# A change to a kernel

A Trainium2 kernel in raw Bass. Each change is traced through the code before it is run; then its result is given, and at the end why.

## The inputs

The reference program's inputs, by name, type and shape:

~~~text
L0_attn_x: float32 [16, 256, 128]
L0_attn_W_qkv: float32 [128, 384]
L0_attn_ln_gamma: float32 [8]
L0_attn_ln_beta: float32 [8]
L0_attn_W_proj: float32 [128, 128]
L0_attn_b_proj: float32 [128]
L0_ffn_Wqkv: float32 [6, 128, 3072]
L0_ffn_q_scale: float32 [6, 64]
L0_ffn_k_scale: float32 [6, 64]
L0_ffn_Wo: float32 [6, 1024, 128]
L0_ffn_ln_g: float32 [6, 128]
L0_ffn_ln_b: float32 [6, 128]
L0_ffn_W1: float32 [6, 128, 682]
L0_ffn_b1: float32 [6, 682]
L0_ffn_W2: float32 [6, 341, 128]
L0_ffn_b2: float32 [6, 128]
~~~

## The kernel

This version passes the check below. Parts that the changes do not touch are left out, as marked.

~~~python
import numpy as np
import concourse.bass as bass
from concourse import mybir
from contextlib import ExitStack
F32 = mybir.dt.float32
F32R = mybir.dt.float32r
I32 = mybir.dt.int32
ALU = mybir.AluOpType
ACT = mybir.ActivationFunctionType
AX = mybir.AxisListType
P = 128
SEQS, LEN, DM = 16, 256, 128
TOKENS = SEQS * LEN
BLOCKS = LEN // P
TILES = TOKENS // P
W1N, H1, DH1 = 64, 16, 8
DEPTH, HEADS, DH, WIN = 6, 16, 64, 32
INNER = HEADS * DH
PAIRS = HEADS // 2
UNIT = 512
KEYS = 2 * WIN
RING = 4
NBLOCKS = SEQS * BLOCKS
NORMS = 2 * HEADS + BLOCKS
QK_SCALE = 8.0
LN_EPS = 1e-5
HID = int(DM * 4 * 2 / 3)
HTILE = [(0, 128), (128, 128), (256, HID - 256)]
DRAIN = 12
NEG = 3.0e38
LN_IN_SCALE = 65536.0
HALF_LOG = 5.545177444479562
# ... lines 33 to 40 left out
    scale = (base[None, :].astype(np.float32) ** power[:, None]).astype(np.float32)
    scale = np.concatenate([scale, scale], -1)
# ... lines 43 to 48 left out
    seen = (i % WIN <= j) & (j <= i % WIN + WIN)
    first = seen & ((i >= 2 * WIN) | (j >= WIN))
# ... lines 51 to 55 left out
def build(nc, x_in, w_first, wqkv, wo, qkscale, fw1, fw2, vectors, c_rot, c_small, out):
    ctx = ExitStack()
    with ctx:
        def sb(name, shape, dt=F32):
            return ctx.enter_context(nc.sbuf_tensor(name, shape, dt))
        def sem(name):
            return ctx.enter_context(nc.semaphore(name))
        X1 = sb("X1", [P, TILES, DM])
        x1_kept = nc.dram_tensor("x1_kept", (P, TILES * DM), F32, kind="Internal").ap()
        xT = sb("xT", [P, TOKENS])
        rot = sb("rot", [P, 4, BLOCKS, DH])
        MW = BLOCKS * 2 * KEYS
# ... lines 68 to 85 left out
        tab = sb("tab", [P, 2, 4, BLOCKS, DH])
        xs_h = sb("xs_h", [P, 2, LEN], F32R)
        xs_l = sb("xs_l", [P, 2, LEN], F32R)
        sq = sb("sq", [P, 2, INNER])
        ts = sb("ts", [P, 2, INNER])
        qk = sb("qk", [P, 2, 2, INNER])
        ss = sb("ss", [P, NORMS])
        rn0 = sb("rn0", [P, NORMS])
        rnt = sb("rnt", [P, NORMS])
        rn = sb("rn", [P, 2, NORMS])
        qT = sb("qT", [P, PAIRS, 4, 2 * WIN])
        flat_x1 = X1[:, :, :].rearrange("p t c -> p (t c)")
        KT = PAIRS * (WIN + LEN)
        kT = flat_x1[:, 0:KT].rearrange("p (a k) -> p a k", a=PAIRS)
        oT = flat_x1[:, KT:KT + INNER].rearrange("p (a q) -> p a q", a=PAIRS)
        hid = flat_x1[:, KT + INNER:KT + INNER + 3 * LEN].rearrange("p (c q) -> p c q", c=3)
        VA = sb("VA", [P, RING, INNER])
        VB = sb("VB", [P, RING, INNER])
# ... lines 104 to 107 left out
        PT = sb("PT", [P, PAIRS, P])
        xf = sb("xf", [P, 2, LEN])
        f_st = sb("f_st", [P, BLOCKS, 6])
        f_mv = sb("f_mv", [P, BLOCKS, 2])
        f_tok = sb("f_tok", [P, 2, BLOCKS, DM])
# ... lines 113 to 117 left out
        PA0, PA1, PB, PC = (ctx.enter_context(nc.psum_tensor(f"pair{i}", [P, 1024], F32)) for i in range(4))
        banks = [x[:, k * 512:(k + 1) * 512] for x in (PA0, PA1, PB, PC) for k in range(2)]
        STEP = {
# ... lines 121 to 125 left out
        PER_SEQ = {
# ... lines 127 to 129 left out
        LOADS = ("wq_loaded", "qks_loaded", "wo_loaded", "fw1_loaded", "w2_loaded", "g_loaded", "b1_loaded", "b2_loaded")
        PARTS = ("wq_high", "wq_low_q", "wq_low_k", "wq_low_v", "tabled", "w1_high", "w1_ready")
        ONCE = ("x1_stored", "x1_back", "w_loaded", "c_loaded", "rot_loaded", "x_in0", "x_in1", "x_in2", "x_in3", "w_summed", "w_meant", "w_centred", "v_zeroed", "v_cleared")
        FIRST = {
# ... lines 134 to 136 left out
            "a_exp": 1, "a_pT_done": 1, "a_pT_kept": 1, "a_pv_done": 1, "a_inverse": 1, "a_divided": 1, "a_oT_done": 1,
            "a_oT_kept": 1, "a_y_done": 1, "a_resid": 1, "a_stats2": 1, "a_aggr2": 1, "a_z": 1, "a_zT_done": 1, "a_zT_kept": 1,
        }
        S = {n: sem(n) for n in (*STEP, *PER_SEQ, *LOADS, *PARTS, *ONCE, *FIRST, "xf0", "xf1", "vb0", "vb1", "vb2", "vb3", "phase",
                                 "stored", "opened", "o_t", "o_sum", "zeroed",
                                 "cleared", "waited")}
        def apart(e):
            e.sem_inc(S["waited"], 1)
        def give_ahead(e):
            e.sem_inc(S["phase"], PHASE_AHEAD)
            e.sem_inc(S["x_done"], SEQS)
        ENGINES = 4
        PHASE_AHEAD = ENGINES + 1
        def meet(e, number):
            e.drain().then_inc(S["phase"], 1)
            e.wait_ge(S["phase"], number * ENGINES + PHASE_AHEAD)
            apart(e)
        wq_high = (wq_h[:, :], wq_h2[:, :])
        wq_low = (wq_l[:, :], wq_l2[:, :])
        X1_RING = INNER // LEN
        def x1_again(q):
            at = q % X1_RING * LEN
            return wq_raw[:, at:at + LEN].rearrange("p (b c) -> p b c", c=DM)
        def out_rows(q):
            return xT[:, q * LEN:(q + 1) * LEN].rearrange("p (b c) -> p b c", c=DM)
# ... lines 162 to 166 left out
        flat = lambda x: (x.rearrange("p a b c -> p (a b c)") if len(x.shape) == 4
                          else x.rearrange("p a b -> p (a b)"))
        vec_half = sb("vec_half", [P, 1])
        def bc(ap, n, inner):
            return ap.rearrange("p (n o) -> p n o", o=1).broadcast_to([P, n, inner])
        def rep(ap, n, inner):
            return ap.rearrange("p (o d) -> p o d", o=1).broadcast_to([P, n, inner])
        def h3(ap, d):
            return ap.rearrange("p (n d) -> p n d", d=d)
        V_ = nc.vector
        T_ = nc.tensor
        A_ = nc.scalar
        G_ = nc.gpsimd
        def mm(out, lhsT, rhs, start=True, stop=True, **k):
            return T_.matmul(out, lhsT, rhs, start=start, stop=stop, **k)
        def tr(out, in_, idn=None):
            return T_.transpose(out, in_, ident if idn is None else idn)
        HALF1 = H1 // 2
        WIDE1 = H1 * W1N
        NV = DH1 + 1
        NN = 2 * H1 + 2
        V_RING = 6
# ... lines 189 to 198 left out
        kx1 = flat(sq[:, :, :]).rearrange("p (r c) -> p r c", r=2)
        sx1 = Sx[:, :, :, :, :].rearrange("p r a w k -> p r (a w k)")
        pT1 = flat(PT[:, :, :])
        st = flat(qk[:, :, :, :])
        ss1, var1, ln1, y1, nt1 = st[:, 0:2 * H1], st[:, 40:40 + NN], st[:, 80:80 + NN], st[:, 120:120 + NN], st[:, 160:160 + NN]
        rn1 = st[:, 200:280].rearrange("p (r c) -> p r c", r=2)
        mv1 = st[:, 280:288].rearrange("p (r k c) -> p r k c", r=2, k=2)
        st6, st6b = st[:, 288:294], st[:, 296:302]
        mx1, rden1 = st[:, 304:304 + H1], st[:, 320:320 + H1]
        B_S, B_PT, B_IN, B_OUT = PB, PA1, banks[6], banks[7]
# ... lines 209 to 211 left out
        def qkv_b(i):
            return banks[i % 2]
        def nth(name, i, k=None):
            return FIRST[name] * i + (FIRST[name] if k is None else k)
        def tile(i):
            return 0 <= i < TILES
        def norm(s):
            return 0 <= s < TILES + 8
        def first_stage(e, step):
            for s in range(-1, TILES + 9):
                step(e, s)
        def prepare(dve):
            V_.memset(st[:, 0:336], 1.0)
            V_.memset(v1[:, :, :, :], 0.0).then_inc(S["v_zeroed"], 1)
            dve.wait_ge(S["v_zeroed"], 1)
            ones = v1[:, :, :, :].rearrange("p r w (n d) -> p r w n d", d=2 * NV)
            for r in range(V_RING):
                V_.memset(ones[0:W1N, r, :, :, DH1], 1.0)
                last = V_.memset(ones[W1N:P, r, :, :, NV + DH1], 1.0)
            last.then_inc(S["v_cleared"], 1)
            dve.wait_ge(S["w_loaded"], 16)
            V_.tensor_reduce(w_mean, h3(w_qkv[:, 0:2 * P], DH1), axis=AX.X, op=ALU.add).then_inc(S["w_summed"], 1)
            dve.wait_ge(S["w_summed"], 1)
            V_.tensor_scalar(w_mean, w_mean, 1.0 / DH1, None, ALU.mult).then_inc(S["w_meant"], 1)
            dve.wait_ge(S["w_meant"], 1)
            V_.tensor_tensor(h3(wc, DH1), h3(w_qkv[:, 0:2 * P], DH1), bc(w_mean, 2 * H1, DH1), ALU.subtract).then_inc(S["w_centred"], 1)
            dve.wait_ge(S["v_cleared"], 1)
# ... lines 239 to 245 left out
                V_.tensor_tensor(X1[:, i, :], y_b, X1[:, i, :], ALU.add).then_inc(S["a_resid"], 1)
# ... lines 247 to 510 left out
            def __init__(self, e, turn, last=False):
                self.e, self.turn, self.last, self.known = e, turn, last, {}
            def at(self, t):
                self.t = t
                return self
            def times(self, n):
                if isinstance(self.turn, int):
                    return self.turn * n
                if n not in self.known:
                    self.known[n] = self.e.snap(self.turn * n)
                return self.known[n]
            def has(self, back):
                return 0 <= self.t - back and not (self.last and self.t - back >= NBLOCKS)
            def seq(self, ago):
                q, rest = divmod(self.t - ago, BLOCKS)
                return None if rest or q < 0 or (self.last and q >= SEQS) else q
            def norms(self, back):
                return 0 <= self.t - back and not (self.last and self.t - back > NBLOCKS + 4)
            def columns(self, back):
                at = (self.t - back) % NBLOCKS * P
                return slice(at, at + P)
        def tokens(q):
            at = q % SEQS * LEN
            return slice(at, at + LEN)
        def blocks(pl, name, back, k):
            per = STEP[name]
            return pl.times(NBLOCKS * per) + ((pl.t - back) * per + k)
        def seqs(pl, name, q, k):
            per = PER_SEQ[name]
            return pl.times(SEQS * per) + (q * per + k)
        def layers(pl, per, ahead, k):
            return pl.times(per) + (ahead * per + k)
        def shifted_rows(pl, back):
            per = 16 * (2 if (pl.t - back) % BLOCKS else 1)
            return pl.times(NBLOCKS // RING * per) + ((pl.t - back) // RING + 1) * per
        def steps(e, step):
            pl = Place(e, 0)
            for t in range(DRAIN):
                step(e, pl.at(t))
            for turn in range(DEPTH):
                pl = Place(e, turn, turn == DEPTH - 1)
                for t in range(DRAIN, DRAIN + NBLOCKS):
                    step(e, pl.at(t))
        def project(layer, pair, high, low, first):
            w_high, w_low = wq_high[layer % 2], wq_low[layer % 2]
            for u in range(2):
                cols = slice(first + u * UNIT, first + (u + 1) * UNIT)
                out = pair[:, u * UNIT:(u + 1) * UNIT]
                mm(out, high, w_high[:, cols], True, False)
                mm(out, low, w_high[:, cols], False, False)
                last = mm(out, high, w_low[:, cols], False, True)
            return last
        def projections(t):
            return (PA0, PA1) if t % 2 == 0 else (PA1, PA0)
        SLOT = BLOCKS * P
        def feed_banks(t):
            other = projections(t)[1]
            return other[:, 0:UNIT], other[:, UNIT:2 * UNIT], PC[:, UNIT:2 * UNIT]
        def step_pe(e, pl):
# ... lines 570 to 574 left out
            if pl.has(0):
                if b == 0:
                    e.wait_ge(S["xs_ready"], seqs(pl, "xs_ready", t // BLOCKS, 2))
                s = (t // BLOCKS) % 2
                high, low = (x[:, s, b * P:(b + 1) * P] for x in (xs_h, xs_l))
# ... lines 580 to 603 left out
            if pl.has(0):
                if pl.has(1):
                    e.wait_ge(S["v_kept"], blocks(pl, "v_kept", 1, 1))
                if fresh:
                    e.wait_ge(S["wq_low_k"], layers(pl, 2, t // NBLOCKS, 2))
                project(layer, other, high, low, INNER).then_inc(S["k_done"], 1)
            if pl.has(1):
                e.wait_ge(S["scaled"], blocks(pl, "scaled", 1, 1))
                if pl.has(3):
                    e.wait_ge(S["pT_kept"], blocks(pl, "pT_kept", 3, 1))
                for a in range(PAIRS):
                    last = tr(PC[:, a * P:(a + 1) * P], qk[:, then, 0, a * P:(a + 1) * P])
                last.then_inc(S["qkT_done"], 1)
            if pl.has(3):
# ... lines 618 to 702 left out
            if q is not None:
                e.wait_ge(S[f"xf{q % 2}"], pl.times(SEQS // 2 * 32) + (q // 2 + 1) * 32)
                if pl.has(1):
                    e.wait_ge(S["qkT_kept"], blocks(pl, "qkT_kept", 1, 2))
# ... lines 707 to 711 left out
            if pl.has(1):
                bb = (t - 1) % BLOCKS
                if t == 1:
                    for u in range(2):
                        last = mm(PB[:, u * UNIT:(u + 1) * UNIT], xs_h[:, 0, 0:P], wq_h[:, 0:UNIT])
                    last.then_inc(S["opened"], 1)
                e.wait_ge(S["masked"], blocks(pl, "masked", 1, 1))
                e.wait_ge(S["qkT_kept"], blocks(pl, "qkT_kept", 1, 2))
# ... lines 720 to 728 left out
            if pl.has(3):
# ... lines 730 to 734 left out
                if (t - 3) % NBLOCKS == 0:
                    e.wait_ge(S["wo_loaded"], layers(pl, 16, (t - 3) // NBLOCKS, 16))
                for a in range(PAIRS):
                    last = mm(PC[:, 0:P], wo_sb[:, a, :], oT[:, a, :], a == 0, a == PAIRS - 1)
                last.then_inc(S["y_done"], 1)
        def step_act(e, pl):
            t, r, b, now = pl.t, pl.t % RING, pl.t % BLOCKS, pl.t % 2
            one, other = projections(t)
            bank0, bank1, bank2 = feed_banks(t)
            if pl.has(0):
                e.wait_ge(S["q_done"], blocks(pl, "q_done", 0, 1))
                if pl.has(1):
                    e.wait_ge(S["summed"], blocks(pl, "summed", 1, 1))
                A_.activation(sq[:, 0, :], one[:, :], ACT.Square).then_inc(S["squared"], 1)
            if pl.has(3):
                e.wait_ge(S["pT_done"], blocks(pl, "pT_done", 3, 1))
                A_.activation(PT[:, :, :].rearrange("p a q -> p (a q)"), PC[:, :], ACT.Copy).then_inc(S["pT_kept"], 1)
            if pl.has(2):
                e.wait_ge(S["shifted"], blocks(pl, "shifted", 2, 1))
                rows = Sx[:, now, :, :, :].rearrange("p a w k -> p (a w k)")
                A_.activation(rows, rows, ACT.Exp).then_inc(S["exp_done"], 1)
            if pl.has(0):
                e.wait_ge(S["k_done"], blocks(pl, "k_done", 0, 1))
# ... lines 758 to 772 left out
            if pl.has(3):
                e.wait_ge(S["av_done"], blocks(pl, "av_done", 3, 1))
                A_.activation(oT[:, :, :].rearrange("p a (h q) -> p h a q", h=2),
                              PB[:, :].rearrange("p (h a q) -> p h a q", h=2, a=PAIRS), ACT.Copy).then_inc(S["o_kept"], 1)
            if pl.has(0):
                e.wait_ge(S["v_done"], blocks(pl, "v_done", 0, 1))
                if pl.has(4):
                    e.wait_ge(S["av_done"], blocks(pl, "av_done", 4, 1))
                if pl.has(3):
                    e.wait_ge(S[f"vb{(r + 1) % RING}"], shifted_rows(pl, 3))
                A_.activation(VA[:, r, :], one[:, :], ACT.Copy).then_inc(S["v_kept"], 1)
            if pl.has(1):
                e.wait_ge(S["qkT_done"], blocks(pl, "qkT_done", 1, 2))
                bb = (t - 1) % BLOCKS
                A_.activation(kT[:, :, WIN + bb * P:WIN + (bb + 1) * P], h3(PC[:, :], P), ACT.Copy).then_inc(S["qkT_kept"], 1)
            q = pl.seq(9)
            if q is not None:
                e.wait_ge(S["turned_back"], seqs(pl, "turned_back", q, 1))
# ... lines 791 to 796 left out
                A_.activation(f_h[:, :], bank1[:, 0:LEN], ACT.Identity, scale=vec_g[:, 0:1],
                              bias=vec_g[:, 1:2]).then_inc(S["x_kept"], 1)
            q = pl.seq(10)
            if q is not None:
# ... lines 801 to 805 left out
                for c, (lo, size) in enumerate(HTILE):
                    e.wait_ge(S["w1_done"], seqs(pl, "w1_done", q, c + 1))
                    A_.activation(hid[0:size, c, :], (bank0, bank1, bank2)[c][0:size, 0:LEN], ACT.Gelu,
                                  bias=vec_b1[0:size, 3 + c:4 + c]).then_inc(S["gelu_done"], 1)
                A_.preload_act_table_set("natural_log_exp_and_others")
            if pl.norms(0):
                e.wait_ge(S["guarded"], blocks(pl, "guarded", 0, 1))
                if pl.norms(1):
                    e.wait_ge(S["normed"], blocks(pl, "normed", 1, 1))
                A_.activation(rnt[:, :], ss[:, :], ACT.Ln, scale=LN_IN_SCALE).then_inc(S["ln_done"], 1)
                e.wait_ge(S["ln_done"], blocks(pl, "ln_done", 0, 1))
                A_.activation(rn0[:, :], rnt[:, :], ACT.Exp, scale=-0.5, bias=vec_half[:, 0:1]).then_inc(S["seeded"], 1)
            q = pl.seq(7)
            if q is not None:
                e.wait_ge(S["normed"], blocks(pl, "normed", 1, 1))
                if q:
                    e.wait_ge(S["turned_back"], seqs(pl, "turned_back", q - 1, 1))
# ... lines 823 to 827 left out
            if q is not None:
                e.wait_ge(S["v_done"], blocks(pl, "v_done", 0, 1))
                round_x(e, pl, q)
            if not pl.last and t in ROUNDED_AT:
# ... lines 832 to 838 left out
        LOADED_AT = (12, 19, 25)
        ROUNDED_AT = (15, 21, 27)
        LOW_AT = (16, 18, 22, 24, 28, 30)
        TABLES_AT = (14, 20)
        def round_projection(layer, k):
            part = slice(k * INNER, (k + 1) * INNER)
            A_.activation(wq_high[layer % 2][:, part], wq_raw[:, :], ACT.Copy).then_inc(S["wq_high"], 1)
        def round_x(e, pl, q):
            e.wait_ge(S["x_done"], seqs(pl, "x_done", q, 1))
            at = q % SEQS * LEN
            A_.activation(xs_h[0:64, q % 2, :], xT[0:64, at:at + LEN], ACT.Copy).then_inc(S["xs_hi"], 1)
            A_.activation(xs_h[64:P, q % 2, 1:LEN], xT[64:P, at:at + LEN - 1], ACT.Copy).then_inc(S["xs_hi"], 1)
        def rest_of_x(e, pl, q):
            e.wait_ge(S["xs_hi"], seqs(pl, "xs_hi", q, 2))
            at = q % SEQS * LEN
            G_.tensor_tensor(xs_l[0:64, q % 2, :], xT[0:64, at:at + LEN], xs_h[0:64, q % 2, :].bitcast(F32),
                             ALU.subtract).then_inc(S["xs_ready"], 1)
            G_.tensor_tensor(xs_l[64:P, q % 2, 1:LEN], xT[64:P, at:at + LEN - 1],
                             xs_h[64:P, q % 2, 1:LEN].bitcast(F32), ALU.subtract).then_inc(S["xs_ready"], 1)
        def tables(e, pl, ahead, i):
            e.wait_ge(S["qks_loaded"], layers(pl, 16, ahead, 16))
            to = tab[:, (pl.turn + ahead) % 2, :, :, :]
            swapped = (qks[:, i, :].rearrange("p (o a c) -> p o a c", o=1, a=2)[:, :, ::-1, :]
                       .broadcast_to([P, BLOCKS, 2, DH // 2]))
            G_.tensor_tensor(to[:, 2 * i, :, :], rot[:, 2 * i, :, :], rep(qks[:, i, :], BLOCKS, DH),
                             ALU.mult).then_inc(S["tabled"], 1)
            G_.tensor_tensor(to[:, 2 * i + 1, :, :].rearrange("p b (a c) -> p b a c", a=2),
                             rot[:, 2 * i + 1, :, :].rearrange("p b (a c) -> p b a c", a=2), swapped,
                             ALU.mult).then_inc(S["tabled"], 1)
        def rest_of_projection(e, pl, ahead, k, half):
            layer = pl.turn + ahead
            part = slice(k * INNER + half * UNIT, k * INNER + (half + 1) * UNIT)
            e.wait_ge(S["wq_high"], layers(pl, 3, ahead, k + 1))
            G_.tensor_tensor(wq_low[layer % 2][:, part], wq_raw[:, half * UNIT:(half + 1) * UNIT], wq_high[layer % 2][:, part].bitcast(F32),
                             ALU.subtract).then_inc(S["wq_low_" + "qkv"[k]], 1)
        def step_dve(e, pl):
            t, b, now = pl.t, pl.t % BLOCKS, pl.t % 2
            one, other = projections(t)
            bank0, bank1, bank2 = feed_banks(t)
            halves = dict(a=2, c=DH // 2)
            factors = tab[:, (pl.turn + t // NBLOCKS) % 2, :, :, :]
            def rotate(kind, source):
                V_.tensor_tensor(h3(qk[:, now, kind, :], DH), h3(source[:, :], DH), rep(factors[:, 2 * kind, b, :], HEADS, DH), ALU.mult)
                swapped = source[:, :].rearrange("p (h a c) -> p h a c", **halves)[:, :, ::-1, :]
                sines = (factors[:, 2 * kind + 1, b, :].rearrange("p (o a c) -> p o a c", o=1, a=2)
                         .broadcast_to([P, HEADS, 2, DH // 2]))
                V_.tensor_tensor(ts[:, kind, :].rearrange("p (h a c) -> p h a c", **halves), swapped, sines,
                                 ALU.mult).then_inc(S["rotated"], 1)
            def square_sums(kind):
                V_.tensor_reduce(ss[:, kind * HEADS:(kind + 1) * HEADS], h3(sq[:, kind, :], DH), axis=AX.X,
                                 op=ALU.add).then_inc(S["summed"], 1)
            def write_mask(back):
                if not pl.has(back):
                    return
                if pl.has(back + 2):
                    e.wait_ge(S["o_kept"], blocks(pl, "o_kept", back + 2, 1))
                elif not pl.has(back + 1):
                    e.wait_ge(S["opened"], 1)
                else:
                    e.wait_ge(S["shifted"], blocks(pl, "shifted", back + 1, 1))
                bb = (t - back) % BLOCKS
                V_.tensor_copy(h3(PB[:, :], P), rep(mask[:, bb * P:(bb + 1) * P], PAIRS, P)).then_inc(S["masked"], 1)
            def update_x():
                if pl.has(4):
                    e.wait_ge(S["y_done"], blocks(pl, "y_done", 4, 1))
                    V_.tensor_tensor(xT[:, pl.columns(4)], PC[:, 0:P], xT[:, pl.columns(4)], ALU.add).then_inc(S["x_updated"], 1)
# ... lines 905 to 909 left out
            if pl.has(2):
# ... lines 911 to 913 left out
                V_.tensor_tensor(Sx[:, now, :, :, :].rearrange("p a w k -> p (a w) k"), h3(PB[:, :], KEYS),
                                 bc(mx[:, now, :], HEADS, KEYS), ALU.subtract).then_inc(S["shifted"], 1)
            if b == 1:
                update_x()
            if pl.has(0):
                if t % NBLOCKS == 0:
                    e.wait_ge(S["tabled"], layers(pl, 4, t // NBLOCKS, 4))
                e.wait_ge(S["squared"], blocks(pl, "squared", 0, 1))
                if pl.has(2):
                    e.wait_ge(S["qkT_done"], blocks(pl, "qkT_done", 2, 2))
                if pl.has(1):
                    e.wait_ge(S["added"], blocks(pl, "added", 1, 1))
                rotate(0, one)
                if pl.has(1):
                    e.wait_ge(S["newton"], blocks(pl, "newton", 1, 1))
                square_sums(0)
                e.wait_ge(S["squared"], blocks(pl, "squared", 0, 2))
                if pl.has(1):
                    e.wait_ge(S["added"], blocks(pl, "added", 1, 2))
                rotate(1, other)
                write_mask(1)
                square_sums(1)
            else:
                write_mask(1)
            if pl.has(2):
                e.wait_ge(S["exp_done"], blocks(pl, "exp_done", 2, 1))
                V_.tensor_reduce(den[:, now, :], Sx[:, now, :, :, :].rearrange("p a w k -> p (a w) k"), axis=AX.X,
                                 op=ALU.add).then_inc(S["rows_summed"], 1)
                e.wait_ge(S["rows_summed"], blocks(pl, "rows_summed", 2, 1))
                V_.reciprocal(rden[:, now, :], den[:, now, :]).then_inc(S["inverted"], 1)
            q = pl.seq(11)
            if q is not None:
# ... lines 946 to 954 left out
                V_.tensor_tensor(out_rows(q), x1_again(q), h3(bank0[:, LEN:2 * LEN], P), ALU.add).then_inc(S["o_sum"], 1)
# ... lines 956 to 982 left out
        def step_pool(e, pl):
            t, b, now, then = pl.t, pl.t % BLOCKS, pl.t % 2, (pl.t - 1) % 2
            if pl.has(1):
                e.wait_ge(S["normed"], blocks(pl, "normed", 1, 1))
                for kind in range(2):
                    x = h3(qk[:, then, kind, :], DH)
                    e.wait_ge(S["added"], blocks(pl, "added", 1, kind + 1))
                    G_.tensor_tensor(x, x, bc(rn[:, then, kind * HEADS:(kind + 1) * HEADS], HEADS, DH),
                                     ALU.mult).then_inc(S["scaled"], 1)
            q = pl.seq(10)
            if q is not None:
                if q % SEQS == 0:
                    e.wait_ge(S["w1_high"], layers(pl, 1, q // SEQS, 1))
                    G_.tensor_tensor(w1_l[:, :], w1_raw[:, :], w1_h[:, :].bitcast(F32), ALU.subtract).then_inc(S["w1_ready"], 1)
                e.wait_ge(S["x_kept"], seqs(pl, "x_kept", q, 1))
                if q:
                    e.wait_ge(S["w1_done"], seqs(pl, "w1_done", q - 1, 3))
                G_.tensor_tensor(f_l[:, :], f_x[:, :], f_h[:, :].bitcast(F32), ALU.subtract).then_inc(S["low_done"], 1)
            q = pl.seq(-1)
            if q is not None:
                e.wait_ge(S["scaled"], blocks(pl, "scaled", 1, 2))
                rest_of_x(e, pl, q)
                e.wait_ge(S["xs_ready"], seqs(pl, "xs_ready", q, 2))
            if pl.has(0):
                for kind in range(2):
                    e.wait_ge(S["rotated"], blocks(pl, "rotated", 0, kind + 1))
                    G_.tensor_tensor(qk[:, now, kind, :], qk[:, now, kind, :], ts[:, kind, :], ALU.add).then_inc(S["added"], 1)
                    if kind == 0 and not pl.last and t in LOW_AT:
                        rest_of_projection(e, pl, 1, LOW_AT.index(t) // 2, LOW_AT.index(t) % 2)
                    if kind == 0 and not pl.last and t in TABLES_AT:
                        tables(e, pl, 1, TABLES_AT.index(t))
            if pl.norms(0):
                if pl.has(0):
                    e.wait_ge(S["summed"], blocks(pl, "summed", 0, 2))
                if pl.seq(6) is not None:
                    e.wait_ge(S["varied"], seqs(pl, "varied", pl.seq(6), 1))
                apart(e)
                G_.tensor_scalar(ss[:, :], ss[:, :], 1e-24, None, ALU.max).then_inc(S["guarded"], 1)
            if pl.has(2):
                e.wait_ge(S["inverted"], blocks(pl, "inverted", 2, 1))
                x = Sx[:, now, :, :, :].rearrange("p a w k -> p (a w) k")
                G_.tensor_tensor(x, x, bc(rden[:, now, :], HEADS, KEYS), ALU.mult).then_inc(S["weighed"], 1)
            if pl.norms(0):
                e.wait_ge(S["seeded"], blocks(pl, "seeded", 0, 1))
                G_.tensor_tensor(rnt[:, :], ss[:, :], rn0[:, :], ALU.mult).then_inc(S["newton"], 1)
                e.wait_ge(S["newton"], blocks(pl, "newton", 0, 1))
                G_.tensor_tensor(rnt[:, :], rnt[:, :], rn0[:, :], ALU.mult).then_inc(S["newton"], 1)
                e.wait_ge(S["newton"], blocks(pl, "newton", 0, 2))
                apart(e)
                G_.tensor_scalar(rnt[:, :], rnt[:, :], -0.5, 1.5, ALU.mult, ALU.add).then_inc(S["newton"], 1)
                e.wait_ge(S["newton"], blocks(pl, "newton", 0, 3))
                if pl.has(2):
                    e.wait_ge(S["scaled"], blocks(pl, "scaled", 2, 2))
                if t % 2 == 0 and pl.seq(8) is not None:
                    e.wait_ge(S["xn_done"], seqs(pl, "xn_done", pl.seq(8), 1))
                G_.tensor_tensor(rn[:, now, :], rnt[:, :], rn0[:, :], ALU.mult).then_inc(S["normed"], 1)
        def step_sp(sp, pl):
# ... lines 1040 to 1080 left out
            if q is not None:
# ... lines 1082 to 1087 left out
                sp.dma_start(xf[0:64, q % 2, :], xT[0:64, at:at + LEN]).then_inc(S[f"xf{q % 2}"], 16)
                sp.dma_start(xf[64:P, q % 2, 1:LEN], xT[64:P, at:at + LEN - 1]).then_inc(S[f"xf{q % 2}"], 16)
            if pl.has(0):
                shift_values(sp, pl)
        def shift_values(sp, pl):
            r, b = pl.t % RING, pl.t % BLOCKS
            done = S[f"vb{r}"]
            sp.wait_ge(S["v_kept"], blocks(pl, "v_kept", 0, 1))
            apart(sp)
            if pl.has(4):
                sp.wait_ge(S["av_done"], blocks(pl, "av_done", 4, 1))
                apart(sp)
            sp.dma_start(VB[WIN:P, r, :], VA[0:P - WIN, r, :]).then_inc(done, 16)
            if b == 1:
                sp.dma_start(VB[0:WIN, r, :], VA[P - WIN:P, r - 1, :]).then_inc(done, 16)
        def clear(dve):
            dve.wait_ge(S["x1_stored"], 16 * 4)
            V_.memset(kT[:, :, 0:WIN], 0.0)
            V_.memset(qT[:, :, :, :], 0.0)
            for r in range(0, RING, BLOCKS):
                V_.memset(VB[0:WIN, r, :], 0.0)
            for x in (xs_h, xs_l):
                V_.memset(x[64:P, :, 0:1].bitcast(F32), 0.0)
            V_.memset(xf[64:P, :, 0:1], 0.0)
            V_.memset(ss[:, :], 1.0).then_inc(S["cleared"], 1)
        @block.sync
        def _(sp):
            tiles_in = x_in.rearrange("(t p) d -> p t d", p=P)
            sp.dma_start(X1[:, 0:8, :], tiles_in[:, 0:8, :]).then_inc(S["x_in0"], 16)
            sp.dma_start(w1_raw[:, 0:w_first.shape[1]], w_first).then_inc(S["w_loaded"], 16)
            sp.dma_start(small[:, :], c_small).then_inc(S["c_loaded"], 16)
            sp.dma_start(X1[:, 8:16, :], tiles_in[:, 8:16, :]).then_inc(S["x_in1"], 16)
            sp.dma_start(X1[:, 16:24, :], tiles_in[:, 16:24, :]).then_inc(S["x_in2"], 16)
            sp.dma_start(X1[:, 24:32, :], tiles_in[:, 24:32, :]).then_inc(S["x_in3"], 16)
            sp.dma_start(rot[:, :, :, :].rearrange("p a b c -> p (a b c)"), c_rot).then_inc(S["rot_loaded"], 16)
            sp.dma_start(wq_raw[:, :], wqkv[0, :, 0:INNER]).then_inc(S["wq_loaded"], 16)
            sp.dma_start(qks[:, :, :].rearrange("p a b -> p (a b)"), qkscale[0, :, :]).then_inc(S["qks_loaded"], 16)
            sp.dma_start(wo_sb[:, :, :].rearrange("p a b -> p (a b)"), wo[0, :, :]).then_inc(S["wo_loaded"], 16)
            sp.dma_start(w2_sb[:, :, :].rearrange("p a b -> p (a b)"), fw2[0, :, :]).then_inc(S["w2_loaded"], 16)
            sp.dma_start(vec_g[:, :], vectors[0, :, 0:2]).then_inc(S["g_loaded"], 16)
            sp.dma_start(vec_b1[:, :], vectors[0, :, 2:8]).then_inc(S["b1_loaded"], 16)
            sp.dma_start(vec_b2[:, :], vectors[0, :, 8:10]).then_inc(S["b2_loaded"], 16)
            for k in range(1, 3):
                sp.wait_ge(S["wq_low_" + "qk"[k - 1]], 2)
                sp.dma_start(wq_raw[:, :], wqkv[0, :, k * INNER:(k + 1) * INNER]).then_inc(S["wq_loaded"], 16)
            for g in range(4):
                sp.wait_ge(S["a_resid"], nth("a_resid", 8 * g + 7))
                sp.dma_start(x1_kept[:, g * 8 * DM:(g + 1) * 8 * DM], flat_x1[:, g * 8 * DM:(g + 1) * 8 * DM]).then_inc(S["x1_stored"], 16)
            sp.wait_ge(S["cleared"], 1)
            sp.dma_start(w1_raw[:, :], fw1[0, :, :]).then_inc(S["fw1_loaded"], 16)
            steps(sp, step_sp)
            o = out.rearrange("(t p) d -> p t d", p=P)
            for q in range(SEQS):
                sp.wait_ge(S["o_sum"], q + 1)
                sp.dma_start(o[:, q * BLOCKS:(q + 1) * BLOCKS, :], out_rows(q)).then_inc(S["stored"], 16)
            sp.wait_ge(S["stored"], 16 * SEQS)
        @block.gpsimd
        def _(pool):
            give_ahead(pool)
            G_.memset(eps[:, :], LN_EPS)
            G_.memset(vec_half[:, :], HALF_LOG).then_inc(S["zeroed"], 1)
            first = Place(pool, 0).at(0)
            pool.wait_ge(S["w_loaded"], 16)
            pool.wait_ge(S["c_loaded"], 16)
            first_stage(pool, first_pool)
            meet(pool, 1)
            pool.wait_ge(S["cleared"], 1)
            rest_of_x(pool, first, 0)
            steps(pool, step_pool)
        @block.scalar
        def _(act):
            act.wait_ge(S["zeroed"], 1)
            A_.preload_act_table_set("natural_log_exp_and_others")
            first = Place(act, 0).at(0)
            act.wait_ge(S["w_loaded"], 16)
            act.wait_ge(S["v_cleared"], 1)
            first_stage(act, first_act)
            meet(act, 1)
            act.wait_ge(S["cleared"], 1)
            for q in range(2):
                round_x(act, first, q)
            steps(act, step_act)
        @block.vector
        def _(dve):
            prepare(dve)
            first_stage(dve, first_dve)
            meet(dve, 1)
            clear(dve)
            steps(dve, step_dve)
        @block.tensor
        def _(pe):
            pe.wait_ge(S["c_loaded"], 16)
            pe.wait_ge(S["w_centred"], 1)
            first_stage(pe, first_pe)
            meet(pe, 1)
            pe.wait_ge(S["cleared"], 1)
            steps(pe, step_pe)
def kernel(L0_attn_x, L0_attn_W_qkv, L0_attn_ln_gamma, L0_attn_ln_beta, L0_attn_W_proj, L0_attn_b_proj, L0_ffn_Wqkv,
           L0_ffn_q_scale, L0_ffn_k_scale, L0_ffn_Wo, L0_ffn_ln_g, L0_ffn_ln_b, L0_ffn_W1, L0_ffn_b1, L0_ffn_W2,
           L0_ffn_b2):
    import concourse.bacc as bacc
    from concourse.bass_utils import run_bass_kernel_spmd
    a = lambda x: np.ascontiguousarray(x)
    wide = lambda x: np.broadcast_to(a(x)[None, :], (P, x.shape[0]))
    first = np.concatenate([a(L0_attn_W_qkv), a(L0_attn_W_proj), wide(L0_attn_b_proj),
                            np.tile(a(L0_attn_ln_gamma), H1)[:, None], np.tile(a(L0_attn_ln_beta), H1)[:, None]], 1)
    scales = np.stack([a(L0_ffn_q_scale), a(L0_ffn_k_scale)], 1).reshape(DEPTH, 1, 2 * DH)
    w2 = np.zeros((DEPTH, 3 * P, DM), np.float32)
    w2[:, :HID] = a(L0_ffn_W2)
    vectors = np.zeros((DEPTH, P, 10), np.float32)
    vectors[:, :, 0], vectors[:, :, 1], vectors[:, :, 8] = a(L0_ffn_ln_g), a(L0_ffn_ln_b), a(L0_ffn_b2)
    for k in range(2):
        for j, (lo, size) in enumerate(HTILE):
            vectors[:, :size, 2 + 3 * k + j] = a(L0_ffn_b1)[:, k * HID + lo:k * HID + lo + size]
    c_rot, c_small = consts()
    w = a(L0_ffn_Wqkv)
    arrays = {
        "x_in": a(L0_attn_x).reshape(TOKENS, DM),
        "w_first": first,
        "wqkv": w,
        "wo": a(L0_ffn_Wo).reshape(DEPTH, PAIRS, P, DM).transpose(0, 2, 1, 3).reshape(DEPTH, P, PAIRS * DM),
        "qkscale": np.broadcast_to(scales, (DEPTH, P, 2 * DH)),
        "fw1": a(L0_ffn_W1),
        "fw2": w2.reshape(DEPTH, 3, P, DM).transpose(0, 2, 1, 3).reshape(DEPTH, P, 3 * DM),
        "vectors": vectors,
        "c_rot": c_rot,
        "c_small": c_small,
    }
    arrays = {k: np.ascontiguousarray(v) for k, v in arrays.items()}
    nc = bacc.Bacc("TRN2", target_bir_lowering=False, num_devices=1)
    args = [nc.dram_tensor(k, v.shape, mybir.dt.from_np(v.dtype), kind="ExternalInput").ap() for k, v in arrays.items()]
    out = nc.dram_tensor("out", (TOKENS, DM), F32, kind="ExternalOutput").ap()
    build(nc, *args, out)
    r = run_bass_kernel_spmd(nc, [arrays], core_ids=[0])
    return r.results[0]["out"].reshape(SEQS, LEN, DM)
~~~

## The check

Each version is built for the chip and then run in the instruction-level simulator with its race detector on. The run must end, and the outputs must be finite and agree with the reference within bounds. A version can fail by a data race, a semaphore race, a deadlock, NaN or inf, wrong values, a read of memory that it has not written, or a refusal by the build. The simulator fills memory that was never written with NaN and refuses most reads of bytes that still belong to an earlier tile.

## Change 1, to the kernel above

~~~diff
--- before.py
+++ after.py
@@ -137,20 +137,13 @@
             "a_exp": 1, "a_pT_done": 1, "a_pT_kept": 1, "a_pv_done": 1, "a_inverse": 1, "a_divided": 1, "a_oT_done": 1,
             "a_oT_kept": 1, "a_y_done": 1, "a_resid": 1, "a_stats2": 1, "a_aggr2": 1, "a_z": 1, "a_zT_done": 1, "a_zT_kept": 1,
         }
-        S = {n: sem(n) for n in (*STEP, *PER_SEQ, *LOADS, *PARTS, *ONCE, *FIRST, "xf0", "xf1", "vb0", "vb1", "vb2", "vb3", "phase",
-                                 "stored", "opened", "o_t", "o_sum", "zeroed",
+        S = {n: sem(n) for n in (*STEP, *PER_SEQ, *LOADS, *PARTS, *ONCE, *FIRST, "xf0", "xf1", "vb0", "vb1", "vb2", "vb3",
+                                 "stored", "opened", "o_t", "o_sum", "zeroed", "emptied",
                                  "cleared", "waited")}
         def apart(e):
             e.sem_inc(S["waited"], 1)
         def give_ahead(e):
-            e.sem_inc(S["phase"], PHASE_AHEAD)
             e.sem_inc(S["x_done"], SEQS)
-        ENGINES = 4
-        PHASE_AHEAD = ENGINES + 1
-        def meet(e, number):
-            e.drain().then_inc(S["phase"], 1)
-            e.wait_ge(S["phase"], number * ENGINES + PHASE_AHEAD)
-            apart(e)
         wq_high = (wq_h[:, :], wq_h2[:, :])
         wq_low = (wq_l[:, :], wq_l2[:, :])
         X1_RING = INNER // LEN
@@ -199,7 +192,7 @@
         kx1 = flat(sq[:, :, :]).rearrange("p (r c) -> p r c", r=2)
         sx1 = Sx[:, :, :, :, :].rearrange("p r a w k -> p r (a w k)")
         pT1 = flat(PT[:, :, :])
-        st = flat(qk[:, :, :, :])
+        st = flat(f_tok[:, :, :, :])
         ss1, var1, ln1, y1, nt1 = st[:, 0:2 * H1], st[:, 40:40 + NN], st[:, 80:80 + NN], st[:, 120:120 + NN], st[:, 160:160 + NN]
         rn1 = st[:, 200:280].rearrange("p (r c) -> p r c", r=2)
         mv1 = st[:, 280:288].rearrange("p (r k c) -> p r k c", r=2, k=2)
@@ -217,8 +210,9 @@
             return 0 <= i < TILES
         def norm(s):
             return 0 <= s < TILES + 8
-        def first_stage(e, step):
-            for s in range(-1, TILES + 9):
+        LAST = TILES - 1
+        def first_stage(e, step, begin, end):
+            for s in range(begin, end):
                 step(e, s)
         def prepare(dve):
             V_.memset(st[:, 0:336], 1.0)
@@ -545,7 +539,7 @@
             return pl.times(NBLOCKS // RING * per) + ((pl.t - back) // RING + 1) * per
         def steps(e, step):
             pl = Place(e, 0)
-            for t in range(DRAIN):
+            for t in range(1, DRAIN):
                 step(e, pl.at(t))
             for turn in range(DEPTH):
                 pl = Place(e, turn, turn == DEPTH - 1)
@@ -560,6 +554,20 @@
                 mm(out, low, w_high[:, cols], False, False)
                 last = mm(out, high, w_low[:, cols], False, True)
             return last
+        def begin_pe(e, k):
+            if k == 0:
+                e.wait_ge(S["emptied"], 2)
+                e.wait_ge(S["a_qkn"], nth("a_qkn", LAST))
+                e.wait_ge(S["a_v_kept"], nth("a_v_kept", LAST))
+                e.wait_ge(S["xs_ready"], 2)
+            elif k == 1:
+                e.wait_ge(S["a_pT_kept"], nth("a_pT_kept", LAST))
+            else:
+                e.wait_ge(S["rotated"], 1)
+            name = "qkv"[k]
+            e.wait_ge(S["wq_low_" + name], 2)
+            pair = projections(0)[k % 2]
+            project(0, pair, xs_h[:, 0, 0:P], xs_l[:, 0, 0:P], k * INNER).then_inc(S[name + "_done"], 1)
         def projections(t):
             return (PA0, PA1) if t % 2 == 0 else (PA1, PA0)
         SLOT = BLOCKS * P
@@ -611,6 +619,9 @@
                 e.wait_ge(S["scaled"], blocks(pl, "scaled", 1, 1))
                 if pl.has(3):
                     e.wait_ge(S["pT_kept"], blocks(pl, "pT_kept", 3, 1))
+                elif t == 1:
+                    e.wait_ge(S["a_zT_kept"], nth("a_zT_kept", LAST))
+                    e.wait_ge(S["a_resid"], nth("a_resid", LAST))
                 for a in range(PAIRS):
                     last = tr(PC[:, a * P:(a + 1) * P], qk[:, then, 0, a * P:(a + 1) * P])
                 last.then_inc(S["qkT_done"], 1)
@@ -712,6 +723,7 @@
             if pl.has(1):
                 bb = (t - 1) % BLOCKS
                 if t == 1:
+                    e.wait_ge(S["cleared"], 1)
                     for u in range(2):
                         last = mm(PB[:, u * UNIT:(u + 1) * UNIT], xs_h[:, 0, 0:P], wq_h[:, 0:UNIT])
                     last.then_inc(S["opened"], 1)
@@ -737,6 +749,26 @@
                 for a in range(PAIRS):
                     last = mm(PC[:, 0:P], wo_sb[:, a, :], oT[:, a, :], a == 0, a == PAIRS - 1)
                 last.then_inc(S["y_done"], 1)
+        def begin_act(e, part):
+            one, other = projections(0)
+            if part == 0:
+                e.wait_ge(S["a_scored"], nth("a_scored", LAST))
+                e.wait_ge(S["q_done"], 1)
+                A_.activation(sq[:, 0, :], one[:, :], ACT.Square).then_inc(S["squared"], 1)
+            elif part == 1:
+                e.wait_ge(S["k_done"], 1)
+                A_.activation(sq[:, 1, :], other[:, :], ACT.Square).then_inc(S["squared"], 1)
+            else:
+                e.wait_ge(S["v_done"], 1)
+                e.wait_ge(S["a_pv_done"], nth("a_pv_done", LAST))
+                A_.activation(VA[:, 0, :], one[:, :], ACT.Copy).then_inc(S["v_kept"], 1)
+        def seed(e, pl):
+            e.wait_ge(S["guarded"], blocks(pl, "guarded", 0, 1))
+            if pl.norms(1):
+                e.wait_ge(S["normed"], blocks(pl, "normed", 1, 1))
+            A_.activation(rnt[:, :], ss[:, :], ACT.Ln, scale=LN_IN_SCALE).then_inc(S["ln_done"], 1)
+            e.wait_ge(S["ln_done"], blocks(pl, "ln_done", 0, 1))
+            A_.activation(rn0[:, :], rnt[:, :], ACT.Exp, scale=-0.5, bias=vec_half[:, 0:1]).then_inc(S["seeded"], 1)
         def step_act(e, pl):
             t, r, b, now = pl.t, pl.t % RING, pl.t % BLOCKS, pl.t % 2
             one, other = projections(t)
@@ -784,6 +816,8 @@
             if pl.has(1):
                 e.wait_ge(S["qkT_done"], blocks(pl, "qkT_done", 1, 2))
                 bb = (t - 1) % BLOCKS
+                if t == 1:
+                    e.wait_ge(S["cleared"], 1)
                 A_.activation(kT[:, :, WIN + bb * P:WIN + (bb + 1) * P], h3(PC[:, :], P), ACT.Copy).then_inc(S["qkT_kept"], 1)
             q = pl.seq(9)
             if q is not None:
@@ -809,12 +843,7 @@
                                   bias=vec_b1[0:size, 3 + c:4 + c]).then_inc(S["gelu_done"], 1)
                 A_.preload_act_table_set("natural_log_exp_and_others")
             if pl.norms(0):
-                e.wait_ge(S["guarded"], blocks(pl, "guarded", 0, 1))
-                if pl.norms(1):
-                    e.wait_ge(S["normed"], blocks(pl, "normed", 1, 1))
-                A_.activation(rnt[:, :], ss[:, :], ACT.Ln, scale=LN_IN_SCALE).then_inc(S["ln_done"], 1)
-                e.wait_ge(S["ln_done"], blocks(pl, "ln_done", 0, 1))
-                A_.activation(rn0[:, :], rnt[:, :], ACT.Exp, scale=-0.5, bias=vec_half[:, 0:1]).then_inc(S["seeded"], 1)
+                seed(e, pl)
             q = pl.seq(7)
             if q is not None:
                 e.wait_ge(S["normed"], blocks(pl, "normed", 1, 1))
@@ -871,22 +900,30 @@
             e.wait_ge(S["wq_high"], layers(pl, 3, ahead, k + 1))
             G_.tensor_tensor(wq_low[layer % 2][:, part], wq_raw[:, half * UNIT:(half + 1) * UNIT], wq_high[layer % 2][:, part].bitcast(F32),
                              ALU.subtract).then_inc(S["wq_low_" + "qkv"[k]], 1)
+        def rotate(pl, kind, source):
+            now, b, halves = pl.t % 2, pl.t % BLOCKS, dict(a=2, c=DH // 2)
+            factors = tab[:, (pl.turn + pl.t // NBLOCKS) % 2, :, :, :]
+            V_.tensor_tensor(h3(qk[:, now, kind, :], DH), h3(source[:, :], DH), rep(factors[:, 2 * kind, b, :], HEADS, DH), ALU.mult)
+            swapped = source[:, :].rearrange("p (h a c) -> p h a c", **halves)[:, :, ::-1, :]
+            sines = (factors[:, 2 * kind + 1, b, :].rearrange("p (o a c) -> p o a c", o=1, a=2)
+                     .broadcast_to([P, HEADS, 2, DH // 2]))
+            V_.tensor_tensor(ts[:, kind, :].rearrange("p (h a c) -> p h a c", **halves), swapped, sines,
+                             ALU.mult).then_inc(S["rotated"], 1)
+        def square_sums(kind):
+            V_.tensor_reduce(ss[:, kind * HEADS:(kind + 1) * HEADS], h3(sq[:, kind, :], DH), axis=AX.X,
+                             op=ALU.add).then_inc(S["summed"], 1)
+        def begin_dve(e, kind):
+            if kind == 0:
+                e.wait_ge(S["emptied"], 2)
+                e.wait_ge(S["tabled"], 4)
+                e.wait_ge(S["a_qkv_done"], nth("a_qkv_done", LAST))
+            e.wait_ge(S["squared"], kind + 1)
+            rotate(Place(e, 0).at(0), kind, projections(0)[kind])
+            square_sums(kind)
         def step_dve(e, pl):
             t, b, now = pl.t, pl.t % BLOCKS, pl.t % 2
             one, other = projections(t)
             bank0, bank1, bank2 = feed_banks(t)
-            halves = dict(a=2, c=DH // 2)
-            factors = tab[:, (pl.turn + t // NBLOCKS) % 2, :, :, :]
-            def rotate(kind, source):
-                V_.tensor_tensor(h3(qk[:, now, kind, :], DH), h3(source[:, :], DH), rep(factors[:, 2 * kind, b, :], HEADS, DH), ALU.mult)
-                swapped = source[:, :].rearrange("p (h a c) -> p h a c", **halves)[:, :, ::-1, :]
-                sines = (factors[:, 2 * kind + 1, b, :].rearrange("p (o a c) -> p o a c", o=1, a=2)
-                         .broadcast_to([P, HEADS, 2, DH // 2]))
-                V_.tensor_tensor(ts[:, kind, :].rearrange("p (h a c) -> p h a c", **halves), swapped, sines,
-                                 ALU.mult).then_inc(S["rotated"], 1)
-            def square_sums(kind):
-                V_.tensor_reduce(ss[:, kind * HEADS:(kind + 1) * HEADS], h3(sq[:, kind, :], DH), axis=AX.X,
-                                 op=ALU.add).then_inc(S["summed"], 1)
             def write_mask(back):
                 if not pl.has(back):
                     return
@@ -923,14 +960,14 @@
                     e.wait_ge(S["qkT_done"], blocks(pl, "qkT_done", 2, 2))
                 if pl.has(1):
                     e.wait_ge(S["added"], blocks(pl, "added", 1, 1))
-                rotate(0, one)
+                rotate(pl, 0, one)
                 if pl.has(1):
                     e.wait_ge(S["newton"], blocks(pl, "newton", 1, 1))
                 square_sums(0)
                 e.wait_ge(S["squared"], blocks(pl, "squared", 0, 2))
                 if pl.has(1):
                     e.wait_ge(S["added"], blocks(pl, "added", 1, 2))
-                rotate(1, other)
+                rotate(pl, 1, other)
                 write_mask(1)
                 square_sums(1)
             else:
@@ -1100,16 +1137,20 @@
             sp.dma_start(VB[WIN:P, r, :], VA[0:P - WIN, r, :]).then_inc(done, 16)
             if b == 1:
                 sp.dma_start(VB[0:WIN, r, :], VA[P - WIN:P, r - 1, :]).then_inc(done, 16)
+        def empty(e):
+            G_.memset(ss[:, :], 1.0)
+            G_.memset(qT[:, :, :, :], 0.0).then_inc(S["emptied"], 1)
+            e.wait_ge(S["emptied"], 1)
+            for x in (xs_h, xs_l):
+                G_.memset(x[64:P, :, 0:1].bitcast(F32), 0.0)
+            G_.memset(xf[64:P, :, 0:1], 0.0).then_inc(S["emptied"], 1)
         def clear(dve):
-            dve.wait_ge(S["x1_stored"], 16 * 4)
-            V_.memset(kT[:, :, 0:WIN], 0.0)
-            V_.memset(qT[:, :, :, :], 0.0)
+            dve.wait_ge(S["a_y_done"], nth("a_y_done", LAST))
             for r in range(0, RING, BLOCKS):
                 V_.memset(VB[0:WIN, r, :], 0.0)
-            for x in (xs_h, xs_l):
-                V_.memset(x[64:P, :, 0:1].bitcast(F32), 0.0)
-            V_.memset(xf[64:P, :, 0:1], 0.0)
-            V_.memset(ss[:, :], 1.0).then_inc(S["cleared"], 1)
+            dve.wait_ge(S["x1_stored"], 16 * 4)
+            dve.wait_ge(S["a_z"], nth("a_z", LAST))
+            V_.memset(kT[:, :, 0:WIN], 0.0).then_inc(S["cleared"], 1)
         @block.sync
         def _(sp):
             tiles_in = x_in.rearrange("(t p) d -> p t d", p=P)
@@ -1133,6 +1174,8 @@
             for g in range(4):
                 sp.wait_ge(S["a_resid"], nth("a_resid", 8 * g + 7))
                 sp.dma_start(x1_kept[:, g * 8 * DM:(g + 1) * 8 * DM], flat_x1[:, g * 8 * DM:(g + 1) * 8 * DM]).then_inc(S["x1_stored"], 16)
+            shift_values(sp, Place(sp, 0).at(0))
+            sp.wait_ge(S["a_zT_done"], nth("a_zT_done", LAST))
             sp.wait_ge(S["cleared"], 1)
             sp.dma_start(w1_raw[:, :], fw1[0, :, :]).then_inc(S["fw1_loaded"], 16)
             steps(sp, step_sp)
@@ -1146,13 +1189,15 @@
             give_ahead(pool)
             G_.memset(eps[:, :], LN_EPS)
             G_.memset(vec_half[:, :], HALF_LOG).then_inc(S["zeroed"], 1)
+            empty(pool)
+            pool.wait_ge(S["emptied"], 2)
             first = Place(pool, 0).at(0)
             pool.wait_ge(S["w_loaded"], 16)
             pool.wait_ge(S["c_loaded"], 16)
-            first_stage(pool, first_pool)
-            meet(pool, 1)
-            pool.wait_ge(S["cleared"], 1)
+            first_stage(pool, first_pool, -1, TILES + 2)
             rest_of_x(pool, first, 0)
+            first_stage(pool, first_pool, TILES + 2, TILES + 9)
+            step_pool(pool, first)
             steps(pool, step_pool)
         @block.scalar
         def _(act):
@@ -1161,26 +1206,41 @@
             first = Place(act, 0).at(0)
             act.wait_ge(S["w_loaded"], 16)
             act.wait_ge(S["v_cleared"], 1)
-            first_stage(act, first_act)
-            meet(act, 1)
-            act.wait_ge(S["cleared"], 1)
+            first_stage(act, first_act, -1, TILES + 1)
+            act.wait_ge(S["emptied"], 2)
+            act.wait_ge(S["a_zT_kept"], nth("a_zT_kept", 2 * BLOCKS - 1))
             for q in range(2):
                 round_x(act, first, q)
+            first_stage(act, first_act, TILES + 1, TILES + 6)
+            begin_act(act, 0)
+            first_stage(act, first_act, TILES + 6, TILES + 7)
+            begin_act(act, 1)
+            first_stage(act, first_act, TILES + 7, TILES + 8)
+            begin_act(act, 2)
+            first_stage(act, first_act, TILES + 8, TILES + 9)
+            seed(act, first)
             steps(act, step_act)
         @block.vector
         def _(dve):
             prepare(dve)
-            first_stage(dve, first_dve)
-            meet(dve, 1)
+            first_stage(dve, first_dve, -1, TILES + 6)
+            begin_dve(dve, 0)
+            first_stage(dve, first_dve, TILES + 6, TILES + 7)
+            begin_dve(dve, 1)
+            first_stage(dve, first_dve, TILES + 7, TILES + 9)
             clear(dve)
             steps(dve, step_dve)
         @block.tensor
         def _(pe):
             pe.wait_ge(S["c_loaded"], 16)
             pe.wait_ge(S["w_centred"], 1)
-            first_stage(pe, first_pe)
-            meet(pe, 1)
-            pe.wait_ge(S["cleared"], 1)
+            first_stage(pe, first_pe, -1, TILES + 5)
+            begin_pe(pe, 0)
+            first_stage(pe, first_pe, TILES + 5, TILES + 6)
+            begin_pe(pe, 1)
+            first_stage(pe, first_pe, TILES + 6, TILES + 7)
+            begin_pe(pe, 2)
+            first_stage(pe, first_pe, TILES + 7, TILES + 9)
             steps(pe, step_pe)
 def kernel(L0_attn_x, L0_attn_W_qkv, L0_attn_ln_gamma, L0_attn_ln_beta, L0_attn_W_proj, L0_attn_b_proj, L0_ffn_Wqkv,
            L0_ffn_q_scale, L0_ffn_k_scale, L0_ffn_Wo, L0_ffn_ln_g, L0_ffn_ln_b, L0_ffn_W1, L0_ffn_b1, L0_ffn_W2,
~~~

### Trace

1. Hunks in order.
- Semaphores: `phase` and `meet` go, `emptied` comes.
- `st` moves from `qk` to `f_tok`.
- `first_stage` takes a range; `steps` starts at t = 1.
- `begin_pe`: block 0's projections into PA0, PA1, PA0.
- `step_pe`, t = 1: waits before the PC transposes and before the PB opening.
- `begin_act`, `seed`: block 0's squares into `sq`, copy into `VA[:, 0]`, Ln and Exp.
- `step_act`, t = 1: `cleared` before the `kT` write.
- `rotate`, `square_sums` hoisted; `begin_dve` added.
- `empty` on GpSimd (`ss`, `qT`, `xs_h`, `xs_l`, `xf`); `clear` keeps `VB`, `kT`.
- SP: `shift_values` for t = 0, wait on `a_zT_done`.
- Engine programs: step 0 is interleaved with the tail of the first stage.

2. Shape and build. `f_tok` is 2·2·128 = 512 fp32 columns; the highest slice of `st` ends at 336. It fits. The semaphore count is unchanged. The new GpSimd memsets address SBUF only and start at partition 0 or 64. `begin_pe` names `projections` before its `def`, but the call comes later. `f_tok` as `st` is first written by `prepare`'s memset.

3. Removed waits. `meet` drained four engines, and `cleared` followed it. Every step-0 access to a buffer aliased by the first stage now needs its own chain. Printed aliases: `kx1` = `sq`, `sx1` = `Sx`, `pT1` = `PT`, `qkv_b` = PA0, `B_PT` = PA1, `B_S` = PB, `B_IN`, `B_OUT` = the second and first-stage halves `banks[6]`, `banks[7]` of PC. The aliases at lines 189 to 198 and the bodies of `first_*` are left out.

4. Step 0 counts. PE gives `q_done`, `k_done`, `v_done` = 1; ACT gives `squared` = 2, `v_kept` = 1, `ln_done`, `seeded` = 1; DVE gives `rotated`, `summed` = 2. At t = 1, `blocks(pl, "squared", 0, 1)` = 3 and `blocks(pl, "summed", 1, 1)` = 1 are consistent with these. `xs_hi` reaches 4 from two `round_x` calls; `xs_ready` reaches 2 from `rest_of_x(pool, first, 0)`. `step_pool` at t = 0 has `seq(-1)` = divmod(1, 2), rest 1, so None. At t = 1 it needs `xs_hi` ≥ 4, already met. Anything else step 0 did in left-out lines of `step_act`, `step_dve`, `step_sp` is unseen.

5. `empty`. Who else touches these bytes early? `xs_h` column 0 of partitions 64 to 127 is zeroed under the bitcast; `round_x` writes `xs_h[0:64, ...]` and `xs_h[64:P, q % 2, 1:LEN]` after `act.wait_ge(S["emptied"], 2)`. GpSimd itself waits `emptied` ≥ 2 before `rest_of_x`. The two increments are separated by `e.wait_ge(S["emptied"], 1)`, so value 1 has one source. The `ss`, `xs_h`, `xs_l` memsets carry no increment of their own; the Trainium skill's "GPSIMD Engine Reference" states per-core in-order service and completion when all eight cores finish, so the later increment covers them. `begin_dve` waits `emptied` ≥ 2 before writing `ss`. Closed.

6. `round_x` early. It reads `xT` columns 0 to 511, tiles 0 to 3. `nth("a_zT_kept", 3)` = 4 covers them. `x_done` is pre-raised to 16, so its own wait orders nothing; the new wait is the guard. GpSimd's read of `xT` follows `xs_hi` ≥ 2, which follows that wait.

7. PSUM in `begin_pe`. k = 0 writes PA0 after `a_qkn` and `a_v_kept` of tile 31, the readers of `qkv_b` by name. k = 1 writes PA1 after `a_pT_kept` of tile 31. k = 2 rewrites PA0 after `rotated` ≥ 1; that DVE instruction follows `squared` ≥ 1, so both readers of q are finished, the first `rotate` instruction by the DVE queue's strict FIFO. ACT and DVE never read PA0 together: rotate waits on the square, and the `VA` copy waits on `v_done`. At t = 1, `one` = PA1; its overwrite guard sits in left-out lines 580 to 603.

8. `sq` over `kx1`. Part 0 waits `a_scored` of tile 31 and writes `sq[:, 0]`; part 1 writes `sq[:, 1]` later on the same queue. Tile 31 uses ring slot 1, and the wait covers it. `VA[:, 0]` is written after `a_pv_done` of tile 31. Both close by name.

9. `shift_values(sp, Place(sp, 0).at(0))`. r = 0, b = 0. It waits `v_kept` ≥ 1 and issues `VB[32:128, 0] <- VA[0:96, 0]`. It stands before `sp.wait_ge(S["cleared"], 1)` and before `a_zT_done`. Is `VB` free then? `clear` memsets `VB[0:WIN, r]`, partitions 0 to 31, disjoint from the DMA's destination. But `clear` now opens with `dve.wait_ge(S["a_y_done"], nth("a_y_done", LAST))` before those memsets, which indicates a first-stage buffer in `VB` read by the y matmul. What orders the DMA? The loop just above ends with `sp.wait_ge(S["a_resid"], nth("a_resid", 31))`; the residual add reads `y_b` of tile 31, which the y matmul produced. So the DMA is issued after the last y matmul, and the suspicion closes.

10. `qk` and `ts` in `begin_dve`. `qk` no longer holds `st`. The wait on `a_qkv_done` of tile 31 covers a matmul operand aliased in `ts` or `qk`; the alias is unseen. `tabled` ≥ 4 covers `tab`. `square_sums` reads `sq` after `squared`.

11. `kT` over `X1`. The memset covers columns below 8·288 = 2304, tiles 0 to 17, after `x1_stored` = 64 and `a_z` of tile 31. ACT's `kT` write at t = 1 waits `cleared`; PE's PB opening does too. `oT` and `hid` are written at t ≥ 3, later on the ACT queue. PE's t = 1 transposes into all of PC wait `a_zT_kept` and `a_resid` of tile 31, the last readers of both first-stage banks. `w1_raw` is reloaded after `a_zT_done` and `cleared`.

12. Deadlock? PE at s = 37 needs `a_qkn`, `a_v_kept` of tile 31 and `xs_ready` (GpSimd before s = 34, needing ACT before s = 33); all earlier. ACT part 0 (before s = 38) needs `q_done`; DVE kind 0 (before 38) needs that square; PE k = 2 (before 39) needs `rotated` 1. PE k = 1 (before 38) needs `a_pT_kept` of tile 31 from ACT; a cycle arises only if ACT's step 36 came behind part 1, which stands before 39, so none. ACT part 2 (before 40) needs `a_pv_done`, which PE can reach. SP waits `v_kept` after issuing the last `x1_kept` store, so `clear` is not blocked. `wq_low_v` ≥ 2 depends on SP's loads issued before the `a_resid` waits. The stage offsets are left out.

13. Later reuse. `f_tok` is written at `seq(5)` or later, `Sx` at t = 2, `PT` at t = 3. These follow chains through `cleared` or the t = 1 PE waits: `Sx` follows scores, which follow the opening; `PT` follows `pT_done`. Table set: Square and Copy are filler functions, and Ln and Exp share the preloaded set.

14. Weighing. No printed line yields a certain fault. A residual race on an unseen alias is possible, a deadlock from stage offsets less so. The riskiest new access is the early DMA into `VB[32:128, 0]`, closed by `sp.wait_ge(S["a_resid"], nth("a_resid", 8 * g + 7))` at g = 3. The forecast is a pass.

Verdict before the run: it passes the check (chance of passing: 62 in 100).

### Result

The version failed with a data race.

~~~text
RaceCondition: Serialization hazard (Pool instruction with Q7 core 4 reading SBUF partitions 64-79 then Pool instruction with Q7 core 0 reading SBUF partitions 64-79): the earlier instruction is Pool instruction #320 and engine Pool is only synchronized with Pool instructions through #317 when the current instruction issues; two Q7 cores both reading, or both writing, the same 16 SBUF partitions at the same time can corrupt data and hang the Pool engine (seen on trn2 hardware). Make the Pool engine wait for the earlier instruction's completion before it issues the current one.
Earlier instruction:
I-2642 :  PL TensorTensor out=[dt.float32@sq_set+512:[[2048, 128], [1, 512]]] in=[dt.float32@VB_set+1856:[[4096, 128], [0, 8], [1, 64]], dt.float32@small_set+384:[[392, 128], [1, 8], [0, 64]]] op=AluOpType.mult  update:S[a_spread]++1
Current instruction:
I-2645 :  PL TensorTensor out=[dt.float32r@xs_l_set+32769:[[512, 64], [1, 255]]] in=[dt.float32@xT_set+262144:[[4096, 64], [1, 255]], dt.float32@xs_h_set+32769:[[512, 64], [1, 255]]] op=AluOpType.subtract  update:S[xs_ready]++1
~~~

## Trying a fix

Earlier Pool instruction #320 (I-2642, `a_spread`) covers 128 partitions, so Q7 core 4 reads partitions 64-79. Current I-2645 is the second subtraction of `rest_of_x`; its operands start at partition 64. Cores count from that start, so core 0 reads partitions 64-79. Pool is synchronized only through #317. In the old order `meet` drained Pool and `cleared` followed; the change puts `rest_of_x(pool, first, 0)` between two `first_stage` ranges, and its wait on `xs_hi` covers no recent Pool work. A repair must complete the Pool's earlier work first. The per-tile count of `a_spread` is not printed, so a counted drain is used. The return has the same slip: the resumed first stage likely issues 128-partition work while the subtraction runs, so `xs_ready` needs a wait for 2, as `step_pool` has.

~~~diff
--- before.py
+++ after.py
@@ -1196,5 +1196,8 @@
             pool.wait_ge(S["c_loaded"], 16)
             first_stage(pool, first_pool, -1, TILES + 2)
+            pool.drain().then_inc(S["emptied"], 1)
+            pool.wait_ge(S["emptied"], 3)
             rest_of_x(pool, first, 0)
+            pool.wait_ge(S["xs_ready"], 2)
             first_stage(pool, first_pool, TILES + 2, TILES + 9)
             step_pool(pool, first)
~~~

The drain completes all earlier Pool work before the subtractions, and the wait on `xs_ready` completes both before Pool resumes. The third increment of `emptied` is ordered after the two that every wait for 2 counts, because Pool waited for them, so those waits stay safe. Both new waits depend on Pool's own work and on `xs_hi`, already required, so no cycle appears. The main risk is a second race on an alias in the left-out first stage. Chance of passing: 72 in 100.

The patched version passed the check.

The run confirms that the drain and the two waits, tried together, clear the message; neither end was tried alone, and no chip ran the patched version. The patch cures the fault and gives up overlap on GpSimd around the call. What GpSimd issues after it rests on left-out lines. The count of `a_spread` did not force a drain: `nth("a_spread", LAST)` supplies it; whether that instruction is issued by then is unseen.

## Why change 1 failed

The rule comes from the message: two Q7 cores must not both read, or both write, the same 16 partitions at once, so a GpSimd instruction that starts at partition 64 must be ordered after the completion of an earlier 128-partition one where both read, or both write, the same partitions. The wait on `xs_hi`, which ScalarE raises, did not order this call after #320. Before the change, the `e.drain()` in `meet` and the wait behind it stood before this call.

The message reports corruption and hangs on trn2. Chip: not run.

The trace in hindsight. Step 6 closed the moved call with "GpSimd's read of `xT` follows `xs_hi` ≥ 2", checking only the ScalarE producer. Step 3 reduced the removed `meet` to "a buffer aliased by the first stage" and missed that its drain also separated GpSimd from its own earlier instructions. No step looked at the first-stage GpSimd instructions on either side of the call. Step 3 also misnames two banks: `banks[6]` is the first half of PC and `banks[7]` the second.

The printed code showed the need. `step_pool` brackets the same call with `e.wait_ge(S["scaled"], ...)` and `e.wait_ge(S["xs_ready"], ...)`, both raised by GpSimd itself. The `[64:P]` memsets in `empty` have an `emptied` wait before them, and the GpSimd program has another right after `empty(pool)`. Step 5 read the first of those as giving "value 1 has one source", which is true, and did not ask why a GpSimd instruction at partition 64 should wait for GpSimd itself.

Step 11 overstates the memset: `kT[:, :, 0:WIN]` ends at column 7·288+31 = 2047, tile 15; tile 17 bounds all of `kT`. Step 14 took the early DMA into `VB` for the riskiest new access; the fault lay in the moved GpSimd call. The run of the patched version showed no second fault.

To carry over. When a change removes a drain or moves a GpSimd instruction among others that start at another partition, check whether two different Q7 cores would both read, or both write, the same 16 partitions. If so, the later instruction needs an explicit GpSimd drain before it, or a wait that covers the earlier one's completion, on GpSimd's own semaphore or through another engine that waited for it. This holds on both sides of the moved instruction. Waits that bracket the same helper at another call site can show what the new site needs.
